# A change to a kernel

A Trainium2 kernel in raw Bass. Each change is traced through the code before it is run; then its result is given, and at the end why.

## The inputs

From the reference program:

~~~python
kernel_name = 'mk_audio_tower_d1_tok_audfeat768_r4_9b4633'
~~~

The reference program's inputs, by name, type and shape:

~~~text
x: float32 [32, 125, 192]
L0_attn_W_down: float32 [192, 192]
L0_attn_b_down: float32 [192]
L0_attn_Wq: float32 [192, 192]
L0_attn_Wk: float32 [192, 192]
L0_attn_Wv: float32 [192, 192]
L0_attn_Wo: float32 [192, 192]
L0_attn_W1: float32 [3, 64, 64]
L0_attn_b1: float32 [3, 1, 64]
L0_attn_ttt_g: float32 [3, 64]
L0_attn_ttt_b: float32 [3, 64]
L0_attn_lr_w: float32 [192, 3]
L0_attn_lr_b: float32 [3]
L0_attn_post_g: float32 [192]
L0_attn_post_b: float32 [192]
L0_attn_norm_g: float32 [192]
L0_attn_norm_b: float32 [192]
L0_attn_W_up: float32 [192, 192]
L0_attn_b_up: float32 [192]
L0_ffn_router_w: float32 [8, 192]
L0_ffn_probe_w: float32 [24, 192]
L0_ffn_router_emb: float32 [8, 24]
L0_ffn_fatigue: float32 [8]
L0_ffn_energy: float32 [8]
L0_ffn_w_fast1: float32 [8, 192, 768]
L0_ffn_w_slow1: float32 [8, 192, 768]
L0_ffn_h_fast1: float32 [8, 192, 768]
L0_ffn_m_gate1: float32 [8]
L0_ffn_b1: float32 [8, 768]
L0_ffn_w_fast2: float32 [8, 768, 192]
L0_ffn_w_slow2: float32 [8, 768, 192]
L0_ffn_h_fast2: float32 [8, 768, 192]
L0_ffn_m_gate2: float32 [8]
L0_ffn_b2: float32 [8, 192]
~~~

## The kernel

This version passes the check below. Parts that the changes do not touch are left out, as marked.

~~~python
from contextlib import ExitStack
import concourse.bass as bass
from concourse import mybir
from concourse.bass import IndirectOffsetOnAxis, ds
F32 = mybir.dt.float32
I32 = mybir.dt.int32
ALU = mybir.AluOpType
ACT = mybir.ActivationFunctionType
AX = mybir.AxisListType
def audio_tower_kernel(nc, io, out):
    B, T_IN, D = io["x"].shape
    SEG = 128
    S = SEG // 2
    H, HD = io["L0_attn_ttt_g"].shape
    E, _, HID = io["L0_ffn_w_fast1"].shape
    DR = io["L0_ffn_probe_w"].shape[0]
    P = 128
    NT = B * S // P
    R = B * H
    KB = D - P
    S_IN = (T_IN + 1) // 2
    BLK = 8
    NB = S // BLK
    G4 = 4
    NG = B * S // 512
    with ExitStack() as ctx:
        def sb(name, shape, dt=F32):
            return ctx.enter_context(nc.sbuf_tensor(name, shape, dt))
        def dram(name, shape, dt=F32):
            return nc.dram_tensor(name, shape, dt, kind="Internal").ap()
        sems = {}
        def sem(name):
            sems[name] = ctx.enter_context(nc.semaphore(name))
            return sems[name]
        arena = sb("arena", [P, 48128])
        at = 0
        def cut(n):
            nonlocal at
            at += n
            return arena[:, at - n:at]
        X = cut(NT * D)
        KQM = cut(R * 2 * S)
        GW = cut(R * HD)
        CC = cut(S * HD)
        MN = cut(S * 2 * BLK)
# ... lines 46 to 51 left out
        hTa = W2[:, 2 * NT * P:3 * NT * P]
        hTb = W2[0:KB + 1, 3 * NT * P:4 * NT * P]
        vk = W2[:, 0:NT * D].rearrange("p (i d) -> p i d", d=D)
        Wd = [GW[:, 0:D], GW[KB:P, D:2 * D]]
        Wkq = [GW[:, 384:768].rearrange("p (h c e) -> p h c e", h=H, c=2),
               GW[0:KB, 768:1152].rearrange("p (h c e) -> p h c e", h=H, c=2)]
        NQV = 2 * D + H
        Wqv = [GW[:, 1152:1152 + NQV], GW[0:KB + 1, 1152 + NQV:1152 + 2 * NQV]]
        qst = GW[:, 2048:2048 + 4 * D].rearrange("p (i d) -> p i d", d=D)
        xT_sb = [KQM[:, k * 2 * P:(k + 1) * 2 * P] for k in range(2)]
        Sm = [KQM[:, 512 + k * P:512 + (k + 1) * P] for k in range(2)]
        Ex = [KQM[:, 768 + k * P:768 + (k + 1) * P] for k in range(2)]
        ExT = [KQM[:, 1024 + k * P:1024 + (k + 1) * P] for k in range(2)]
        kqm = KQM.rearrange("p (r c t) -> p r c t", c=2, t=S)
        gw = GW.rearrange("p (r e) -> p r e", e=HD)
# ... lines 67 to 69 left out
        cc = CC[0:R, :].rearrange("p (t e) -> p t e", e=HD)
        PRS = sb("PRS", [P, 2 * 14 * HD])
        PR = [PRS[:, 14 * HD * k:14 * HD * (k + 1)].rearrange("p (n e) -> p n e", e=HD) for k in range(2)]
        Gst = sb("Gst", [R, 4, HD])
        U = sb("U", [R, 2, HD])
        JK = sb("JK", [R, HD])
        PG = sb("PG", [R, HD])
        PC = sb("PC", [R, HD])
        Wv_ = sb("Wv_", [R, HD])
        M2 = sb("M2", [R, 2, HD])
        MY = sb("MY", [R, 2, 2 * BLK])
        sc = sb("sc", [R, 8])
        usum = sb("usum", [R, 2])
        UC = sb("UC", [R, HD])
        y1 = sb("y1", [R, 2])
        eta96 = sb("eta96", [R, S])
# ... lines 86 to 88 left out
        ident = sb("ident", [P, P])
# ... lines 90 to 101 left out
        etal = sb("etal", [P, H, NT])
        etaT = CC[0:H * NT, NT * D:NT * D + P]
        w0h = sb("w0h", [HD, H, HD])
# ... lines 105 to 108 left out
        def tiles(region, at, n, w=D):
            return [region[:, at + w * k:at + w * (k + 1)] for k in range(n)]
        ZS = tiles(X, 0, 5)
        TN = tiles(X, 960, 2)
        XN = tiles(X, 1344, 3)
# ... lines 114 to 116 left out
        QR = tiles(MN, 512, 2)
# ... lines 118 to 120 left out
        SQ = PRS[:, 768:768 + D]
# ... lines 122 to 124 left out
        emb = sb("emb", [E, DR + 4])
        enT = sb("enT", [DR, E])
        rw = sb("rw", [E, D])
        pw = sb("pw", [DR, D])
        ones8 = sb("ones8", [E, P])
        dg8 = sb("dg8", [E, E])
        dgj = sb("dgj", [E, DR])
        Wr = sb("Wr", [P, 2, 2 * E + DR])
        NR = 2 * E + DR
        LG = CC[:, NT * D:NT * (D + NR)].rearrange("p (i n) -> p i n", n=NR)
# ... lines 135 to 139 left out
        KH = HID // P
# ... lines 141 to 143 left out
        TK = 2
        SLOTS = TK * B * S // P + E
        NI = NT * E
        ka = 0
        def kcut(n):
            nonlocal ka
            ka += n
            return KQM[:, ka - n:ka]
        def rv(n=E):
            return kcut(NT * n).rearrange("p (i e) -> p i e", e=n)
# ... lines 154 to 173 left out
        def gcut(n):
            nonlocal ga
            ga += n
            return GW[:, ga - n:ga]
# ... lines 178 to 185 left out
        XG = [gcut(2 * P) for k in range(4)]
        xgT = gcut(2 * P)
        RL = gcut(HID)
        HT2 = gcut(HID)
        YO = [gcut(D) for k in range(4)]
# ... lines 191 to 195 left out
        bank = [ctx.enter_context(nc.psum_tensor(f"bank{k}", [P, 512], F32)) for k in range(8)]
# ... lines 197 to 202 left out
        consts = sem("consts")
# ... lines 204 to 222 left out
        hmix_st = sem("hmix_st")
        xnT_done = sem("xnT_done")
        xnT_out = sem("xnT_out")
        hd_done = sem("hd_done")
# ... lines 227 to 229 left out
        k_out = sem("k_out")
        q_out = sem("q_out")
        qv_done = sem("qv_done")
        qt_out = sem("qt_out")
        vk_out = sem("vk_out")
        q_st = [sem(f"q_st{k}") for k in range(4)]
        eta_done = sem("eta_done")
        eta_out = sem("eta_out")
        gram_done = sem("gram_done")
        km_out = sem("km_out")
        qm_out = sem("qm_out")
# ... lines 241 to 243 left out
        w0_out = sem("w0_out")
        b0_out = sem("b0_out")
        gw_rep = sem("gw_rep")
        km_st = sem("km_st")
        mn_zero = sem("mn_zero")
        mn_in = sem("mn_in")
        mne_out = sem("mne_out")
        eta_in = sem("eta_in")
# ... lines 252 to 254 left out
        rt_prep = sem("rt_prep")
        rt_sq = sem("rt_sq")
        rt_mm = sem("rt_mm")
# ... lines 258 to 324 left out
        r_out = sem("r_out")
        my_out = sem("my_out")
        m2_out = sem("m2_out")
        pr_out = sem("pr_out")
        g_out = sem("g_out")
        g_in = [sem(f"g_in{k}") for k in range(4)]
        grp_done = sem("grp_done")
        far_done = sem("far_done")
        far_out = sem("far_out")
        a_in = [sem(f"a_in{t}") for t in range(BLK)]
        block = ctx.enter_context(nc.Block())
        SC = float(D) ** -0.5
        FAR0 = 9
        RD = {"nsq": 2, "cnt": 20, "d": 21, "B": 43}
        @block.gpsimd
        def _(eng):
            eng.memset(ident[:, :], 0.0).then_inc(consts, 1)
            eng.memset(maskbd[:, :], 0.0).then_inc(consts, 1)
            eng.memset(negc[:, :], -1.0).then_inc(consts, 1)
            eng.wait_ge(consts, 3)
            eng.affine_select(out=ident[:, :], in_=ident[:, :], compare_op=ALU.not_equal, fill=1.0,
                              base=0, pattern=[[-1, P]], channel_multiplier=1).then_inc(consts, 1)
            eng.wait_ge(consts, 4)
            eng.memset(maskbd[0:S, S:P], -1e30).then_inc(consts, 1)
            eng.memset(maskbd[S:P, 0:S], -1e30).then_inc(consts, 1)
            eng.wait_ge(consts, 6)
            eng.affine_select(out=negc[:, :], in_=negc[:, :], compare_op=ALU.is_ge, fill=0.0,
                              base=0, pattern=[[1, S]], channel_multiplier=-1).then_inc(consts, 1)
            eng.memset(MN, 0.0).then_inc(mn_zero, 1)
            eng.wait_ge(mn_zero, 1)
            eng.memset(W1B[KB:P, :], 0.0).then_inc(w1b_zero, 1)
            eng.wait_ge(w1b_zero, 1)
            na = 0
            for c in range(4):
                e2 = slice(2 * c, 2 * c + 2)
                eng.wait_ge(w_sc, 8 * (c + 1))
                for n in ("w_fast1", "h_fast1"):
                    w = io["L0_ffn_" + n]
                    eng.dma_start(w1a[:, e2, :], w[e2, 0:P, :].rearrange("e p n -> p e n"), accum_op=ALU.add).then_inc(w_acc, 16)
                    eng.dma_start(w1b[0:KB, e2, :], w[e2, P:D, :].rearrange("e p n -> p e n"), accum_op=ALU.add).then_inc(w_acc, 16)
                    na += 32
                    eng.wait_ge(w_acc, na)
# ... lines 367 to 375 left out
            def y_tile(i):
                k = i % 2
                eng.wait_ge(qr_in[k], 16 * (i // 2 + 1))
                eng.tensor_tensor(QR[k], QR[k], btok[:, :], ALU.add).then_inc(qb_out, 1)
                eng.wait_ge(zn_out, i + 1)
                eng.tensor_tensor(ZS[i % 5], ZS[i % 5], gtok[:, :], ALU.mult).then_inc(yg_out, 1)
                eng.wait_ge(yg_out, i + 1)
                eng.wait_ge(qb_out, i + 1)
                eng.tensor_tensor(ZS[i % 5], ZS[i % 5], QR[k], ALU.add).then_inc(y_out, 1)
# ... lines 385 to 405 left out
            def gather(s):
                if s >= 4:
                    eng.wait_ge(xgT_done, s - 3)
                eng.indirect_dma_start(out=XG[s % 4][:, 0:D], out_offset=None, in_=xn_d,
                                       in_offset=IndirectOffsetOnAxis(ap=idx[:, s:s + 1], axis=0)).then_inc(xg_in[s % 4], 16)
            def add(s):
                eng.wait_ge(yo_out, s + 1)
                if s >= 1:
                    eng.wait_ge(y_add, 16 * s)
                eng.indirect_dma_start(out=acc_d, out_offset=IndirectOffsetOnAxis(ap=idx[:, s:s + 1], axis=0), in_=YO[s % 4],
                                       in_offset=None, compute_op=ALU.add).then_inc(y_add, 16)
# ... lines 417 to 428 left out
        CONSTS = 7
        @block.sync
        def _(eng):
# ... lines 432 to 455 left out
            eng.dma_start(emb[:, 0:DR], io["L0_ffn_router_emb"]).then_inc(rt_in, 16)
            eng.dma_start(rw[:, :], io["L0_ffn_router_w"]).then_inc(rt_in, 16)
            eng.dma_start(pw[:, :], io["L0_ffn_probe_w"]).then_inc(rt_in, 16)
            for c, n in enumerate(("post_g", "post_b", "norm_g", "norm_b")):
                for k in range(2):
                    eng.dma_start(gcol[:, k, c:c + 1], io["L0_attn_" + n][KB * k:KB * k + P].rearrange("(k o) -> k o", o=1)).then_inc(rt_in, 16)
            for k in range(2):
                eng.dma_start(mg[:, k, :], io[f"L0_ffn_m_gate{k + 1}"].partition_broadcast(P)).then_inc(rt_in, 16)
            eng.dma_start(ebias[:, :], io["L0_ffn_energy"].partition_broadcast(P)).then_inc(rt_in, 16)
            eng.dma_start(fat[:, :], io["L0_ffn_fatigue"].partition_broadcast(P)).then_inc(rt_in, 16)
            eng.wait_ge(w1b_zero, 1)
            eng.dma_start(W1B[KB:KB + 1, :], io["L0_ffn_b1"].rearrange("e (o n) -> o (e n)", o=1)).then_inc(rt_in, 16)
            for c in range(4):
                e2 = slice(2 * c, 2 * c + 2)
                eng.dma_start(w1a[:, e2, :], io["L0_ffn_w_slow1"][e2, 0:P, :].rearrange("e p n -> p e n")).then_inc(w1_in, 16)
                eng.dma_start(w1b[0:KB, e2, :], io["L0_ffn_w_slow1"][e2, P:D, :].rearrange("e p n -> p e n")).then_inc(w1_in, 16)
            eng.wait_ge(h_out, NT)
            eng.dma_start(hmix_d.rearrange("(i p) d -> p i d", p=P), hmix).then_inc(hmix_st, 16)
            for i in range(NT):
                eng.wait_ge(qt_out, i + 1)
                eng.dma_start(q_d[i * P:(i + 1) * P, :], qst[:, i % 4, :]).then_inc(q_st[i % 4], 16)
            eng.wait_ge(hmix_st, 16)
            eng.wait_ge(eta_out, 1)
            eng.dma_start(eta96[:, :], etaT).then_inc(eta_in, 16)
            def spread(J):
                eng.wait_ge(far_out, 4 * (J + 1))
                if J >= 2:
                    eng.wait_ge(grp_done, BLK * (J - 1) + 6)
                for t in range(BLK):
                    eng.dma_start(ablk[J % 2][:, HD * t:HD * (t + 1)], far_sb[t:R:32, :]).then_inc(a_in[t], 16)
            for q in range(6):
                eng.wait_ge(km_out, 4 * (q + 1))
                eng.dma_start(km_d[:, 16 * q:16 * (q + 1), :], kqm[HD:P, 16 * q:16 * (q + 1), 0, :]).then_inc(km_st, 16)
                if 4 * q + 3 >= FAR0 > 4 * q - 1:
                    spread(0)
                if q == 2:
                    cdv = c_d.rearrange("(i p) d -> p i d", p=P)
                    for k in range(2):
# ... lines 494 to 500 left out
            eng.wait_ge(km_st, 16 * 6)
            eng.wait_ge(mn_zero, 1)
            for J in range(NB):
                n = min(2 * BLK, S - BLK * J)
                eng.dma_start(mn[:, BLK * J:BLK * (J + 1), 0:n],
                              km_d[BLK * J:BLK * (J + 1), :, BLK * J:BLK * J + n].rearrange("s r w -> r s w")).then_inc(mn_in, 16)
            for t in range(S):
                eng.wait_ge(g_out, t + 1)
                eng.dma_start(GW[HD + t:HD + t + 1, :], Gst[:, t % 4, :]).then_inc(g_in[t % 4], 16)
                J = t // BLK
                if t % BLK == 6 and J < NB - 1:
# ... lines 512 to 543 left out
        NW = 7 * 2 + 1 + 2
        @block.tensor
        def _(eng):
            eng.wait_ge(consts, CONSTS)
            def xT(i):
                eng.wait_ge(x_in[i // 4], 32)
                if i >= 2:
                    eng.wait_ge(xT_out, i - 1)
                eng.transpose(bank[i % 2][:, 0:P], xs[:, i, 0:P], ident[:, :])
                eng.transpose(bank[i % 2][:, P:2 * P], xs[:, i, KB:D], ident[:, :]).then_inc(xT_done, 1)
            def scores(i):
                eng.wait_ge(xT_out, i + 1)
                if i >= 2:
                    eng.wait_ge(mx_out, i - 1)
                ps = bank[2 + i % 2][:, 0:P]
                xa, xb = xT_sb[i % 2][:, 0:P], xT_sb[i % 2][KB:P, P:2 * P]
                eng.matmul(ps, xa, xa, start=True, stop=False)
                eng.matmul(ps, xb, xb, start=False, stop=True).then_inc(s_done, 1)
            def eT(i):
                eng.wait_ge(exp_out, i + 1)
                if i >= 2:
                    eng.wait_ge(eT_out, i - 1)
                eng.transpose(bank[4 + i % 2][:, 0:P], Ex[i % 2], ident[:, :]).then_inc(eT_done, 1)
            def mix(i):
                eng.wait_ge(eT_out, i + 1)
                if i >= 2:
                    eng.wait_ge(h_out, i - 1)
                eng.matmul(bank[6 + i % 2][:, 0:D], ExT[i % 2], xs[:, i, :], start=True, stop=True).then_inc(o_done, 1)
# ... lines 572 to 580 left out
            def xnT(i):
                eng.wait_ge(xn_out, i + 1)
                if i >= 2:
                    eng.wait_ge(xnT_out, i - 1)
                eng.transpose(bank[i % 2][:, 0:P], xs[:, i, 0:P], ident[:, :])
                eng.transpose(bank[i % 2][:, P:2 * P], xs[:, i, KB:D], ident[:, :]).then_inc(xnT_done, 1)
            def down(g):
                eng.wait_ge(xnT_out, 4 * (g + 1))
                if g == 0:
                    eng.wait_ge(w_in, 16 * NW)
                if g >= 1:
                    eng.wait_ge(hT_out, 2 * g)
                tiles = slice(4 * g, 4 * g + 4)
                for m, (a, b) in enumerate(((0, P), (P, D))):
                    ps = bank[2 + m][0:b - a, :]
                    eng.matmul(ps, Wd[0][:, a:b], xnTs[:, tiles, 0, :], start=True, stop=False)
                    eng.matmul(ps, Wd[1][:, a:b], xnTs[KB:P, tiles, 1, :], start=False, stop=True).then_inc(hd_done, 1)
            for i in range(NT):
                xnT(i)
                if i % 4 == 3:
                    down(i // 4)
            def kq(n):
                g, h = divmod(n, H)
                eng.wait_ge(hT_out, 2 * (g + 1))
                if n >= 2:
                    eng.wait_ge(k_out, n - 1)
                    eng.wait_ge(q_out, n - 1)
                cols = slice(512 * g, 512 * (g + 1))
                ps = bank[4 + n % 2]
                eng.matmul(ps[:, :], Wkq[0][:, h, :, :].rearrange("p c e -> p (c e)"), hTa[:, cols], start=True, stop=False)
                eng.matmul(ps[:, :], Wkq[1][:, h, :, :].rearrange("p c e -> p (c e)"), hTb[0:KB, cols], start=False, stop=True).then_inc(kq_done, 1)
            def qv(i):
                if i == 0:
                    eng.wait_ge(wprep, 4)
                if i >= 2:
                    eng.wait_ge(qt_out, i - 1)
                    eng.wait_ge(vk_out, i - 1)
                cols = slice(P * i, P * (i + 1))
                ps = bank[6 + i % 2][:, 0:NQV]
                eng.matmul(ps, hTa[:, cols], Wqv[0], start=True, stop=False)
                eng.matmul(ps, hTb[:, cols], Wqv[1], start=False, stop=True).then_inc(qv_done, 1)
            for g in range(NG):
                for h in range(H):
                    kq(H * g + h)
                for i in range(4 * g, 4 * g + 4):
                    qv(i)
            eng.wait_ge(vk_out, NT)
            eng.transpose(bank[0][0:H * NT, 0:P], etal[:, :, :].rearrange("p h i -> p (h i)"), ident[:, :]).then_inc(eta_done, 1)
            def grams(n):
                if n == 0:
                    eng.wait_ge(k_out, H * NG)
                    eng.wait_ge(q_out, H * NG)
                ps = bank[1 + n % 3]
                if n >= 3:
                    eng.wait_ge(qm_out, n - 2)
                for j in range(4):
                    mm = eng.matmul(ps[0:S, P * j:P * (j + 1)], kqm[0:HD, 4 * n + j, 0, :],
                                    kqm[0:HD, 4 * n + j, :, :].rearrange("p c t -> p (c t)"), start=True, stop=True)
                mm.then_inc(gram_done, 1)
            def far(J, part, span=16):
                K = HD + BLK * max(0, J - 1)
                for j in range(span * part, min(span * (part + 1), R)):
                    b, h = divmod(j, H)
                    row = 32 * h + b
                    if j % 24 == 0 and J >= 1:
                        eng.wait_ge(far_out, 4 * (J - 1) + j // 24 + 1)
                    mm = eng.matmul(bank[4 + b // 8][32 * h:32 * h + 32, HD * (b % 8):HD * (b % 8 + 1)],
                                    kqm[0:K, row, 0:2, :].rearrange("p c t -> p (c t)")[:, BLK * J:BLK * J + 32],
                                    gw[0:K, row, :], start=True, stop=True)
                    if j % 24 == 23:
                        mm.then_inc(far_done, 1)
            idr = ident[0:R, 0:R]
            def open_z(J):
                eng.matmul(bank[J % 2][0:R, :], idr, b0r[:, :].unsqueeze(1).broadcast_to([R, BLK, HD]),
                           start=True, stop=False, skip_group_check=True)
            eng.wait_ge(rt_prep, 5)
            eng.transpose(bank[6][0:DR, 0:E], emb[:, 0:DR], ident[0:E, 0:E]).then_inc(rt_mm, 1)
            for n in range(4):
                grams(n)
            eng.wait_ge(rt_prep, 6)
            for k in range(2):
                ch = slice(KB * k, KB * k + P)
                o = NR * k
                eng.matmul(bank[7][:, o:o + E], rw[:, ch], ident[0:E, 0:E], start=True, stop=False, skip_group_check=True)
                eng.matmul(bank[7][:, o:o + E], ones8[:, :], dg8[:, :], start=False, stop=True, skip_group_check=True)
                eng.matmul(bank[7][:, o + E:o + 2 * E], pw[:, ch], enT[:, :], start=True, stop=True, skip_group_check=True)
                eng.matmul(bank[7][:, o + 2 * E:o + NR], pw[:, ch], ident[0:DR, 0:DR], start=True, stop=True,
                           skip_group_check=True).then_inc(rt_mm, 1)
            for n in range(4, FAR0 + 1):
                grams(n)
            eng.wait_ge(gw_rep, 3)
            eng.wait_ge(rt_prep, 7)
            for part in range(6):
                far(0, part)
            for n in range(FAR0 + 1, R // 4):
                grams(n)
            eng.wait_ge(b0_out, 3)
            eng.wait_ge(eta_out, 1)
            open_z(0)
            for t in range(BLK):
                eng.wait_ge(a_in[t], 16)
            eng.matmul(bank[0][0:R, :], idr, ablk[0], start=False, stop=False, skip_group_check=True).then_inc(grp_done, 1)
            SPAN = 20
            for t in range(S - 2):
# ... lines 685 to 790 left out
            def x_T(s, k, g):
                eng.wait_ge(xg_in[k], 16 * (g + 1))
                eng.transpose(bank[4][:, 0:P], XG[k][:, 0:P], ident[:, :])
                eng.transpose(bank[4][:, P:2 * P], XG[k][:, P:2 * P], ident[:, :]).then_inc(xgT_done, 1)
            def layer1(s):
                e = eng.value_load(ex[0:1, ds(s, 1)], min_val=0, max_val=E - 1)
                eng.wait_ge(xgT_out, s + 1)
                for m in range(2):
                    ps = bank[m][:, 0:HID // 2]
                    o = HID // 2 * m
                    eng.matmul(ps, xgT[:, 0:P], W1A[:, ds(e * HID + o, HID // 2)], start=True, stop=False)
                    eng.matmul(ps, xgT[:, P:2 * P], W1B[:, ds(e * HID + o, HID // 2)], start=False, stop=True).then_inc(l1_done, 1)
            def layer2(s):
                e = eng.value_load(ex[0:1, ds(s, 1)], min_val=0, max_val=E - 1)
                if not (isinstance(s, int) and s == 0):
                    eng.wait_ge(yb_out, s)
                eng.wait_ge(hid_out, 2 * s + 2)
                for c in range(KH):
                    mm = eng.matmul(bank[7][:, 0:D], HT2[:, P * c:P * (c + 1)], W2[:, ds(e * (KH * D) + D * c, D)],
                                    start=c == 0, stop=c == KH - 1)
                mm.then_inc(l2_done, 1)
            def hid_T(s):
                eng.wait_ge(relu_out, 2 * s + 2)
                for c in range(KH):
                    mm = eng.transpose(bank[5 + c // 3][:, P * (c % 3):P * (c % 3 + 1)], RL[:, P * c:P * (c + 1)], ident[:, :])
                    if c % 3 == 2:
                        mm.then_inc(hid_done, 1)
            def slots(g, first, last):
                for k in range(4):
                    s = 4 * g + k
                    layer1(s)
                    if not (last and k == 3):
                        x_T(s + 1, (k + 1) % 4, g + (k + 1) // 4)
                    if not (first and k == 0):
                        layer2(s - 1)
                    hid_T(s)
# ... lines 827 to 833 left out
        def _(eng):
# ... lines 835 to 857 left out
            for i in range(NT):
                eng.wait_ge(xnT_done, i + 1)
                eng.activation(xnTs[:, i, :, :], bank[i % 2][:, 0:2 * P].rearrange("p (c t) -> p c t", c=2), ACT.Copy).then_inc(xnT_out, 1)
                if i % 4 == 3:
                    g = i // 4
                    cols = slice(512 * g, 512 * (g + 1))
                    eng.wait_ge(hd_done, 2 * g + 2)
                    eng.activation(hTa[:, cols], bank[2][:, :], ACT.Silu, bias=bdc[:, 0:1]).then_inc(hT_out, 1)
                    eng.activation(hTb[0:KB, cols], bank[3][0:KB, :], ACT.Silu, bias=bdc[0:KB, 1:2]).then_inc(hT_out, 1)
            for g in range(NG):
                for n in range(H * g, H * g + H):
                    h = n % H
                    eng.wait_ge(kq_done, n + 1)
                    eng.activation(kqm[0:HD, 32 * h + 8 * g:32 * h + 8 * g + 8, 0, :],
                                   bank[4 + n % 2][0:HD, :].rearrange("p (r t) -> p r t", t=S), ACT.Copy).then_inc(k_out, 1)
                for i in range(4 * g, 4 * g + 4):
                    eng.wait_ge(qv_done, i + 1)
                    if i >= 4:
                        eng.wait_ge(q_st[i % 4], 16 * (i // 4))
                    eng.activation(qst[:, i % 4, :], bank[6 + i % 2][:, 0:D], ACT.Copy).then_inc(qt_out, 1)
            eng.wait_ge(eta_done, 1)
            eng.activation(etaT, bank[0][0:H * NT, 0:P], ACT.Sigmoid).then_inc(eta_out, 1)
            eng.wait_ge(w0_out, 3)
            for k in range(4):
                eng.wait_ge(q_st[k], 16 * NT // 4)
            for h in range(H):
                eng.activation(gw[0:HD, 32 * h:32 * h + 32, :],
                               w0h[:, h, :].unsqueeze(1).broadcast_to([HD, 32, HD]), ACT.Copy).then_inc(gw_rep, 1)
            EV = [3, 4, 5, 6]
            def far_evac(J, k):
                eng.wait_ge(far_done, 4 * J + k + 1)
                if J >= 1:
                    for t in range(BLK):
                        eng.wait_ge(a_in[t], 16 * J)
                eng.activation(far_sb[:, 512 * k:512 * (k + 1)], bank[4 + k][0:R, :], ACT.Copy).then_inc(far_out, 1)
            for n in range(R // 4):
                eng.wait_ge(gram_done, n + 1)
                eng.activation(kqm[HD:P, 4 * n:4 * n + 4, 0, :],
                               bank[1 + n % 3][0:S, :].rearrange("p (r c t) -> p r c t", c=2, t=S)[:, :, 0, :],
                               ACT.Copy, scale=-1.0, bias=-1.0).then_inc(km_out, 1)
                if n == FAR0:
                    for k in range(4):
                        far_evac(0, k)
            HH = HID // 2
            pieces = []
            for e in range(E):
# ... lines 904 to 931 left out
            def sd(ready, n, k, i, eps, done):
                eng.wait_ge(ready, i + 1)
                eng.activation(mvs[:, k, i % 3, 2:3], mvs[:, k, i % 3, 1:2], ACT.Sqrt, bias=epsc[:, eps:eps + 1]).then_inc(done, 1)
# ... lines 935 to 973 left out
            def x_out(s):
                eng.wait_ge(xgT_done, s + 1)
                if not (isinstance(s, int) and s == 0):
                    eng.wait_ge(l1_done, 2 * s)
                eng.activation(xgT, bank[4][:, 0:2 * P], ACT.Copy).then_inc(xgT_out, 1)
            def square(s):
                if not (isinstance(s, int) and s == 0):
                    eng.wait_ge(l2_done, s)
                for m in range(2):
                    eng.wait_ge(hid_done, 2 * s + m + 1)
                    eng.activation(HT2[:, HH * m:HH * (m + 1)], bank[5 + m][:, 0:HH], ACT.Square).then_inc(hid_out, 1)
# ... lines 985 to 991 left out
        @block.vector
        def _(eng):
            eng.memset(X, 0.0).then_inc(x_zero, 1)
            for k in range(2):
                eng.memset(PR[k][:, :, :], 0.0)
            eng.memset(epsc[:, 1:2], 1e-6)
            eng.memset(epsc[:, 0:1], 1e-5).then_inc(wprep, 1)
            eng.memset(hTb[KB:KB + 1, :], 1.0).then_inc(wprep, 1)
            eng.memset(Wqv[1][KB:KB + 1, :], 0.0).then_inc(wprep, 1)
            for j in range(NT + 3):
                if 0 <= j - 1 < NT:
# ... lines 1003 to 1006 left out
                    if i == 0:
                        eng.wait_ge(consts, CONSTS)
                    eng.tensor_tensor_reduce(Sm[i % 2], bank[2 + i % 2][:, 0:P], maskbd[:, :], 1.0, -3e38,
                                             ALU.add, ALU.max, rowm[:, i:i + 1]).then_inc(mx_out, 1)
# ... lines 1011 to 1045 left out
            eng.wait_ge(rows_in, 16 * 7)
            eng.tensor_reduce(w0m[:, :], w0h[:, :, :], AX.X, ALU.add).then_inc(w0_out, 1)
            eng.tensor_reduce(b0m[:, 0:1], b0r[:, :], AX.X, ALU.add).then_inc(b0_out, 1)
            eng.tensor_tensor(g2r[:, :], g2r[:, :], g2r[:, :], ALU.mult)
            eng.wait_ge(w0_out, 1)
            eng.tensor_scalar(w0m[:, :], w0m[:, :], -1.0 / HD, None, ALU.mult).then_inc(w0_out, 1)
            eng.wait_ge(b0_out, 1)
            eng.tensor_scalar(b0m[:, 1:2], b0m[:, 0:1], -1.0 / HD, None, ALU.mult).then_inc(b0_out, 1)
            eng.wait_ge(w0_out, 2)
            eng.tensor_tensor(w0h[:, :, :], w0h[:, :, :], w0m[:, :].unsqueeze(2).broadcast_to([HD, H, HD]), ALU.add).then_inc(w0_out, 1)
            eng.wait_ge(b0_out, 2)
            eng.tensor_scalar(b0r[:, :], b0r[:, :], b0m[:, 1:2], None, ALU.add).then_inc(b0_out, 1)
            eng.wait_ge(w_in, 16 * NW)
            for a, n in ((0, P), (1, KB)):
                w = Wqv[a][0:n, D:2 * D].rearrange("p (h e) -> p h e", h=H)
                ins = eng.tensor_tensor(w, w, Wkq[a][:, :, 0, :], ALU.subtract)
            ins.then_inc(wprep, 1)
            for g in range(NG):
                for n in range(H * g, H * g + H):
                    h = n % H
                    eng.wait_ge(kq_done, n + 1)
                    eng.tensor_copy(kqm[0:HD, 32 * h + 8 * g:32 * h + 8 * g + 8, 1, :],
                                    bank[4 + n % 2][HD:P, :].rearrange("p (r t) -> p r t", t=S)).then_inc(q_out, 1)
                for i in range(4 * g, 4 * g + 4):
                    eng.wait_ge(qv_done, i + 1)
                    if i == 0:
                        eng.wait_ge(hd_done, 2 * NG)
                    eng.wait_ge(qt_out, i + 1)
                    eng.tensor_copy(etal[:, :, i], bank[6 + i % 2][:, 2 * D:NQV])
                    eng.tensor_tensor(vk[:, i, :], btok[:, :], bank[6 + i % 2][:, D:2 * D], ALU.subtract).then_inc(vk_out, 1)
            b0v = b0t[:, :].rearrange("p (h e) -> p h e", h=H)
            eng.wait_ge(vk_out, NT)
            for n in range(R // 4):
                eng.wait_ge(gram_done, n + 1)
                eng.wait_ge(km_out, n + 1)
                eng.scalar_tensor_tensor(kqm[HD:P, 4 * n:4 * n + 4, 1, :],
                                         bank[1 + n % 3][0:S, :].rearrange("p (r c t) -> p r c t", c=2, t=S)[:, :, 1, :],
                                         1.0, negc[:, :].unsqueeze(1).broadcast_to([S, 4, S]),
                                         ALU.add, ALU.mult).then_inc(qm_out, 1)
                if n < 4:
                    v = vk[:, 4 * n:4 * n + 4, :]
                    eng.tensor_tensor(v, v, gtok[:, :].unsqueeze(1).broadcast_to([P, 4, D]), ALU.mult).then_inc(c_chain, 1)
                elif n < 8:
                    q = n - 4
# ... lines 1090 to 1098 left out
                    eng.wait_ge(c_chain, 9)
                    eng.tensor_tensor(v, v, cmean[:, 24 * q:24 * q + 24].unsqueeze(2).broadcast_to([P, 24, HD]),
                                      ALU.subtract).then_inc(c_out, 1)
                if n == 1:
                    eng.wait_ge(rt_mm, 1)
                    eng.tensor_copy(enT[:, :], bank[6][0:DR, 0:E]).then_inc(rt_prep, 1)
                if n == 5:
                    eng.wait_ge(rt_mm, 3)
                    eng.tensor_copy(Wr[:, :, :].rearrange("p c n -> p (c n)"), bank[7][:, 0:2 * NR]).then_inc(rt_prep, 1)
                if n == 12:
                    eng.wait_ge(c_out, 2)
                    eng.tensor_reduce(cmean[:, 0:H], b0v, AX.X, ALU.add).then_inc(b0t_out, 1)
# ... lines 1111 to 1113 left out
                if n == 14:
                    eng.wait_ge(b0t_out, 2)
                    eng.tensor_tensor(b0v, b0v, cmean[:, 0:H].unsqueeze(2).broadcast_to([P, H, HD]), ALU.subtract).then_inc(b0t_out, 1)
            eng.wait_ge(eta_in, 16)
            eng.tensor_scalar(eta96[:, :], eta96[:, :], 1.0 / HD, None, ALU.mult).then_inc(mne_out, 1)
            eng.wait_ge(mne_out, 1)
            eng.wait_ge(mn_in, 16 * NB)
            eng.tensor_tensor(mn, mn, eta96[:, :].unsqueeze(2).broadcast_to([R, S, 2 * BLK]), ALU.mult).then_inc(mne_out, 1)
            eng.wait_ge(mne_out, 2)
            eng.wait_ge(c_in, 16 * H)
            def z_next(t):
                J, i = divmod(t, BLK)
                z = bank[J % 2][0:R, HD * i:HD * (i + 1)]
                eng.wait_ge(grp_done, max(1, t))
                if t == 0:
                    eng.tensor_scalar(U[:, 0, :], z, 1.0, None, ALU.mult, ALU.add, accum_out=usum[:, 0:1]).then_inc(u_out, 1)
                    return
                ip = (t - 1) % BLK
                eng.wait_ge(m2_out, t)
                eng.scalar_tensor_tensor(U[:, t % 2, :], M2[:, (t - 1) % 2, :], MY[:, (t - 1) % 2, ip + 1:ip + 2], z,
                                         ALU.mult, ALU.add, accum_out=usum[:, t % 2:t % 2 + 1]).then_inc(u_out, 1)
# ... lines 1135 to 1174 left out
            def inv(k, i):
                nri[0] += 1
                eng.reciprocal(mvs[:, k, i % 3, 3:4], mvs[:, k, i % 3, 2:3]).then_inc(ri_out, 1)
                eng.wait_ge(ri_out, nri[0])
                return mvs[:, k, i % 3, 0:1], mvs[:, k, i % 3, 3:4]
            nst = [0]
            def stat(k, i, src, done):
                nst[0] += 1
                eng.bn_stats(s6[:, k, :], src).then_inc(st_a, 1)
                eng.wait_ge(st_a, nst[0])
                eng.bn_aggr(mvs[:, k, i % 3, 0:2], s6[:, k, :]).then_inc(done, 1)
# ... lines 1186 to 1243 left out
            def step(ins):
                nd[0] += 1
                ins.then_inc(rt_dve, 1)
                eng.wait_ge(rt_dve, nd[0])
            def bc(t, n=E):
                return t.unsqueeze(2).broadcast_to([P, NT, n])
# ... lines 1250 to 1320 left out
            def relu(s):
                for m in range(2):
                    eng.wait_ge(l1_done, 2 * s + m + 1)
                    if m == 0 and not (isinstance(s, int) and s == 0):
                        eng.wait_ge(hid_done, 2 * s)
                    eng.tensor_scalar(RL[:, HID // 2 * m:HID // 2 * (m + 1)], bank[m][:, 0:HID // 2], 0.0, None, ALU.max).then_inc(relu_out, 1)
            def y_evac(s, k, g):
                e = eng.value_load(ex[0:1, ds(s, 1)], min_val=0, max_val=E - 1)
                if not (isinstance(g, int) and g == 0):
                    eng.wait_ge(y_add, 64 * g)
                eng.wait_ge(l2_done, s + 1)
                eng.tensor_tensor(YO[k], bank[7][:, 0:D], b2r[:, ds(e * D, D)], ALU.add).then_inc(yb_out, 1)
                eng.wait_ge(yb_out, s + 1)
                eng.tensor_scalar(YO[k], YO[k], gates[:, ds(s, 1)], None, ALU.mult).then_inc(yo_out, 1)
            def results(g, last):
                for k in range(4):
                    if not (last and k == 3):
                        relu(4 * g + k + 1)
                    y_evac(4 * g + k, k, g)
# ... lines 1340 to 1345 left out
def kernel(**inputs):
# ... lines 1347 to 1351 left out
    for name, a in inputs.items():
        a = np.ascontiguousarray(a)
        arrays["in_" + name] = a
        io[name] = nc.dram_tensor("in_" + name, a.shape, mybir.dt.from_np(a.dtype), kind="ExternalInput").ap()
    B, T, D = inputs["x"].shape
    out = nc.dram_tensor("out_0", (B, (T + 3) // 4 * 2, D), F32, kind="ExternalOutput").ap()
# ... lines 1358 to 1361 left out
~~~

## The check

Each version is built for the chip and then run in the instruction-level simulator with its race detector on. The run must end, and the outputs must be finite and agree with the reference within bounds. A version can fail by a data race, a semaphore race, a deadlock, NaN or inf, wrong values, a read of memory that it has not written, or a refusal by the build. The simulator fills memory that was never written with NaN and refuses most reads of bytes that still belong to an earlier tile. The race detector takes semaphore waits and drains, with what follows from them, as order. Queue order serves between TensorE's matmuls and transposes, except in the row-tile case below; on another engine it does not order a compute instruction's write after an earlier compute instruction's read, whatever the distance. It also counts as data races, when nothing orders them, two engines on one PSUM bank and 32-partition quadrant, reads included; two matmuls from different row tiles of one tiling mode into one bank and quadrant; and two Pool instructions in which different Q7 cores both read or both write the same 16 partitions, the cores being counted from each operand's start partition. A wait on an engine's compute instruction covers its earlier compute instructions. Most reads of SBUF or PSUM bytes last written under another tensor's name are refused, padding included.

## Change 1, to the kernel above

~~~diff
--- before.py
+++ after.py
@@ -52,12 +52,8 @@
         hTa = W2[:, 2 * NT * P:3 * NT * P]
         hTb = W2[0:KB + 1, 3 * NT * P:4 * NT * P]
         vk = W2[:, 0:NT * D].rearrange("p (i d) -> p i d", d=D)
-        Wd = [GW[:, 0:D], GW[KB:P, D:2 * D]]
-        Wkq = [GW[:, 384:768].rearrange("p (h c e) -> p h c e", h=H, c=2),
-               GW[0:KB, 768:1152].rearrange("p (h c e) -> p h c e", h=H, c=2)]
-        NQV = 2 * D + H
-        Wqv = [GW[:, 1152:1152 + NQV], GW[0:KB + 1, 1152 + NQV:1152 + 2 * NQV]]
-        qst = GW[:, 2048:2048 + 4 * D].rearrange("p (i d) -> p i d", d=D)
+        Wd = [MN[:, 0:D], MN[KB:P, D:2 * D]]
+        qst = X[:, 0:4 * D].rearrange("p (i d) -> p i d", d=D)
         xT_sb = [KQM[:, k * 2 * P:(k + 1) * 2 * P] for k in range(2)]
         Sm = [KQM[:, 512 + k * P:512 + (k + 1) * P] for k in range(2)]
         Ex = [KQM[:, 768 + k * P:768 + (k + 1) * P] for k in range(2)]
@@ -70,6 +66,10 @@
         cc = CC[0:R, :].rearrange("p (t e) -> p t e", e=HD)
         PRS = sb("PRS", [P, 2 * 14 * HD])
         PR = [PRS[:, 14 * HD * k:14 * HD * (k + 1)].rearrange("p (n e) -> p n e", e=HD) for k in range(2)]
+        Wkq = [PRS[:, 0:2 * D].rearrange("p (h c e) -> p h c e", h=H, c=2),
+               PRS[0:KB, 2 * D:4 * D].rearrange("p (h c e) -> p h c e", h=H, c=2)]
+        NQV = 2 * D + H
+        Wqv = [PRS[:, 4 * D:4 * D + NQV], PRS[0:KB + 1, 4 * D + NQV:4 * D + 2 * NQV]]
         Gst = sb("Gst", [R, 4, HD])
         U = sb("U", [R, 2, HD])
         JK = sb("JK", [R, HD])
@@ -325,6 +325,7 @@
         r_out = sem("r_out")
         my_out = sem("my_out")
         m2_out = sem("m2_out")
+        pr_zero = sem("pr_zero")
         pr_out = sem("pr_out")
         g_out = sem("g_out")
         g_in = [sem(f"g_in{k}") for k in range(4)]
@@ -334,7 +335,6 @@
         a_in = [sem(f"a_in{t}") for t in range(BLK)]
         block = ctx.enter_context(nc.Block())
         SC = float(D) ** -0.5
-        FAR0 = 9
         RD = {"nsq": 2, "cnt": 20, "d": 21, "B": 43}
         @block.gpsimd
         def _(eng):
@@ -350,10 +350,16 @@
             eng.wait_ge(consts, 6)
             eng.affine_select(out=negc[:, :], in_=negc[:, :], compare_op=ALU.is_ge, fill=0.0,
                               base=0, pattern=[[1, S]], channel_multiplier=-1).then_inc(consts, 1)
-            eng.memset(MN, 0.0).then_inc(mn_zero, 1)
-            eng.wait_ge(mn_zero, 1)
+            eng.wait_ge(consts, 7)
             eng.memset(W1B[KB:P, :], 0.0).then_inc(w1b_zero, 1)
             eng.wait_ge(w1b_zero, 1)
+            eng.wait_ge(w0_out, 3)
+            for h in range(H):
+                eng.tensor_copy(gw[0:HD, 32 * h:32 * h + 32, :],
+                                w0h[:, h, :].unsqueeze(1).broadcast_to([HD, 32, HD])).then_inc(gw_rep, 1)
+            eng.wait_ge(gw_rep, 3)
+            eng.wait_ge(hd_done, 2 * NG)
+            eng.memset(MN, 0.0).then_inc(mn_zero, 1)
             na = 0
             for c in range(4):
                 e2 = slice(2 * c, 2 * c + 2)
@@ -474,20 +480,19 @@
             for i in range(NT):
                 eng.wait_ge(qt_out, i + 1)
                 eng.dma_start(q_d[i * P:(i + 1) * P, :], qst[:, i % 4, :]).then_inc(q_st[i % 4], 16)
-            eng.wait_ge(hmix_st, 16)
-            eng.wait_ge(eta_out, 1)
-            eng.dma_start(eta96[:, :], etaT).then_inc(eta_in, 16)
             def spread(J):
                 eng.wait_ge(far_out, 4 * (J + 1))
                 if J >= 2:
                     eng.wait_ge(grp_done, BLK * (J - 1) + 6)
                 for t in range(BLK):
                     eng.dma_start(ablk[J % 2][:, HD * t:HD * (t + 1)], far_sb[t:R:32, :]).then_inc(a_in[t], 16)
+            spread(0)
+            eng.wait_ge(hmix_st, 16)
+            eng.wait_ge(eta_out, 1)
+            eng.dma_start(eta96[:, :], etaT).then_inc(eta_in, 16)
             for q in range(6):
                 eng.wait_ge(km_out, 4 * (q + 1))
                 eng.dma_start(km_d[:, 16 * q:16 * (q + 1), :], kqm[HD:P, 16 * q:16 * (q + 1), 0, :]).then_inc(km_st, 16)
-                if 4 * q + 3 >= FAR0 > 4 * q - 1:
-                    spread(0)
                 if q == 2:
                     cdv = c_d.rearrange("(i p) d -> p i d", p=P)
                     for k in range(2):
@@ -599,6 +604,18 @@
                 xnT(i)
                 if i % 4 == 3:
                     down(i // 4)
+            eng.wait_ge(rt_prep, 5)
+            eng.transpose(bank[6][0:DR, 0:E], emb[:, 0:DR], ident[0:E, 0:E]).then_inc(rt_mm, 1)
+            def router():
+                eng.wait_ge(rt_prep, 6)
+                for k in range(2):
+                    ch = slice(KB * k, KB * k + P)
+                    o = NR * k
+                    eng.matmul(bank[7][:, o:o + E], rw[:, ch], ident[0:E, 0:E], start=True, stop=False, skip_group_check=True)
+                    eng.matmul(bank[7][:, o:o + E], ones8[:, :], dg8[:, :], start=False, stop=True, skip_group_check=True)
+                    eng.matmul(bank[7][:, o + E:o + 2 * E], pw[:, ch], enT[:, :], start=True, stop=True, skip_group_check=True)
+                    eng.matmul(bank[7][:, o + 2 * E:o + NR], pw[:, ch], ident[0:DR, 0:DR], start=True, stop=True,
+                               skip_group_check=True).then_inc(rt_mm, 1)
             def kq(n):
                 g, h = divmod(n, H)
                 eng.wait_ge(hT_out, 2 * (g + 1))
@@ -622,17 +639,17 @@
             for g in range(NG):
                 for h in range(H):
                     kq(H * g + h)
+                if g == 0:
+                    router()
+                    eng.wait_ge(rt_prep, 7)
                 for i in range(4 * g, 4 * g + 4):
                     qv(i)
-            eng.wait_ge(vk_out, NT)
-            eng.transpose(bank[0][0:H * NT, 0:P], etal[:, :, :].rearrange("p h i -> p (h i)"), ident[:, :]).then_inc(eta_done, 1)
             def grams(n):
+                ps = bank[n % 4]
                 if n == 0:
-                    eng.wait_ge(k_out, H * NG)
-                    eng.wait_ge(q_out, H * NG)
-                ps = bank[1 + n % 3]
-                if n >= 3:
-                    eng.wait_ge(qm_out, n - 2)
+                    eng.wait_ge(eta_out, 1)
+                if n >= 4:
+                    eng.wait_ge(qm_out, n - 3)
                 for j in range(4):
                     mm = eng.matmul(ps[0:S, P * j:P * (j + 1)], kqm[0:HD, 4 * n + j, 0, :],
                                     kqm[0:HD, 4 * n + j, :, :].rearrange("p c t -> p (c t)"), start=True, stop=True)
@@ -642,6 +659,11 @@
                 for j in range(span * part, min(span * (part + 1), R)):
                     b, h = divmod(j, H)
                     row = 32 * h + b
+                    if j == 0 and J == 0:
+                        eng.wait_ge(qt_out, NT)
+                        eng.wait_ge(vk_out, NT)
+                        eng.wait_ge(k_out, H * NG)
+                        eng.wait_ge(q_out, H * NG)
                     if j % 24 == 0 and J >= 1:
                         eng.wait_ge(far_out, 4 * (J - 1) + j // 24 + 1)
                     mm = eng.matmul(bank[4 + b // 8][32 * h:32 * h + 32, HD * (b % 8):HD * (b % 8 + 1)],
@@ -653,29 +675,16 @@
             def open_z(J):
                 eng.matmul(bank[J % 2][0:R, :], idr, b0r[:, :].unsqueeze(1).broadcast_to([R, BLK, HD]),
                            start=True, stop=False, skip_group_check=True)
-            eng.wait_ge(rt_prep, 5)
-            eng.transpose(bank[6][0:DR, 0:E], emb[:, 0:DR], ident[0:E, 0:E]).then_inc(rt_mm, 1)
-            for n in range(4):
-                grams(n)
-            eng.wait_ge(rt_prep, 6)
-            for k in range(2):
-                ch = slice(KB * k, KB * k + P)
-                o = NR * k
-                eng.matmul(bank[7][:, o:o + E], rw[:, ch], ident[0:E, 0:E], start=True, stop=False, skip_group_check=True)
-                eng.matmul(bank[7][:, o:o + E], ones8[:, :], dg8[:, :], start=False, stop=True, skip_group_check=True)
-                eng.matmul(bank[7][:, o + E:o + 2 * E], pw[:, ch], enT[:, :], start=True, stop=True, skip_group_check=True)
-                eng.matmul(bank[7][:, o + 2 * E:o + NR], pw[:, ch], ident[0:DR, 0:DR], start=True, stop=True,
-                           skip_group_check=True).then_inc(rt_mm, 1)
-            for n in range(4, FAR0 + 1):
-                grams(n)
             eng.wait_ge(gw_rep, 3)
-            eng.wait_ge(rt_prep, 7)
             for part in range(6):
                 far(0, part)
-            for n in range(FAR0 + 1, R // 4):
+            eng.wait_ge(vk_out, NT)
+            eng.transpose(bank[0][0:H * NT, 0:P], etal[:, :, :].rearrange("p h i -> p (h i)"), ident[:, :]).then_inc(eta_done, 1)
+            for n in range(R // 4):
                 grams(n)
             eng.wait_ge(b0_out, 3)
             eng.wait_ge(eta_out, 1)
+            eng.wait_ge(pr_zero, 2)
             open_z(0)
             for t in range(BLK):
                 eng.wait_ge(a_in[t], 16)
@@ -875,14 +884,6 @@
                     if i >= 4:
                         eng.wait_ge(q_st[i % 4], 16 * (i // 4))
                     eng.activation(qst[:, i % 4, :], bank[6 + i % 2][:, 0:D], ACT.Copy).then_inc(qt_out, 1)
-            eng.wait_ge(eta_done, 1)
-            eng.activation(etaT, bank[0][0:H * NT, 0:P], ACT.Sigmoid).then_inc(eta_out, 1)
-            eng.wait_ge(w0_out, 3)
-            for k in range(4):
-                eng.wait_ge(q_st[k], 16 * NT // 4)
-            for h in range(H):
-                eng.activation(gw[0:HD, 32 * h:32 * h + 32, :],
-                               w0h[:, h, :].unsqueeze(1).broadcast_to([HD, 32, HD]), ACT.Copy).then_inc(gw_rep, 1)
             EV = [3, 4, 5, 6]
             def far_evac(J, k):
                 eng.wait_ge(far_done, 4 * J + k + 1)
@@ -890,14 +891,17 @@
                     for t in range(BLK):
                         eng.wait_ge(a_in[t], 16 * J)
                 eng.activation(far_sb[:, 512 * k:512 * (k + 1)], bank[4 + k][0:R, :], ACT.Copy).then_inc(far_out, 1)
+            for k in range(4):
+                eng.wait_ge(q_st[k], 16 * NT // 4)
+            for k in range(4):
+                far_evac(0, k)
+            eng.wait_ge(eta_done, 1)
+            eng.activation(etaT, bank[0][0:H * NT, 0:P], ACT.Sigmoid).then_inc(eta_out, 1)
             for n in range(R // 4):
                 eng.wait_ge(gram_done, n + 1)
                 eng.activation(kqm[HD:P, 4 * n:4 * n + 4, 0, :],
-                               bank[1 + n % 3][0:S, :].rearrange("p (r c t) -> p r c t", c=2, t=S)[:, :, 0, :],
+                               bank[n % 4][0:S, :].rearrange("p (r c t) -> p r c t", c=2, t=S)[:, :, 0, :],
                                ACT.Copy, scale=-1.0, bias=-1.0).then_inc(km_out, 1)
-                if n == FAR0:
-                    for k in range(4):
-                        far_evac(0, k)
             HH = HID // 2
             pieces = []
             for e in range(E):
@@ -992,8 +996,6 @@
         @block.vector
         def _(eng):
             eng.memset(X, 0.0).then_inc(x_zero, 1)
-            for k in range(2):
-                eng.memset(PR[k][:, :, :], 0.0)
             eng.memset(epsc[:, 1:2], 1e-6)
             eng.memset(epsc[:, 0:1], 1e-5).then_inc(wprep, 1)
             eng.memset(hTb[KB:KB + 1, :], 1.0).then_inc(wprep, 1)
@@ -1060,12 +1062,17 @@
                 w = Wqv[a][0:n, D:2 * D].rearrange("p (h e) -> p h e", h=H)
                 ins = eng.tensor_tensor(w, w, Wkq[a][:, :, 0, :], ALU.subtract)
             ins.then_inc(wprep, 1)
+            eng.wait_ge(rt_mm, 1)
+            eng.tensor_copy(enT[:, :], bank[6][0:DR, 0:E]).then_inc(rt_prep, 1)
             for g in range(NG):
                 for n in range(H * g, H * g + H):
                     h = n % H
                     eng.wait_ge(kq_done, n + 1)
                     eng.tensor_copy(kqm[0:HD, 32 * h + 8 * g:32 * h + 8 * g + 8, 1, :],
                                     bank[4 + n % 2][HD:P, :].rearrange("p (r t) -> p r t", t=S)).then_inc(q_out, 1)
+                if g == 0:
+                    eng.wait_ge(rt_mm, 3)
+                    eng.tensor_copy(Wr[:, :, :].rearrange("p c n -> p (c n)"), bank[7][:, 0:2 * NR]).then_inc(rt_prep, 1)
                 for i in range(4 * g, 4 * g + 4):
                     eng.wait_ge(qv_done, i + 1)
                     if i == 0:
@@ -1075,11 +1082,14 @@
                     eng.tensor_tensor(vk[:, i, :], btok[:, :], bank[6 + i % 2][:, D:2 * D], ALU.subtract).then_inc(vk_out, 1)
             b0v = b0t[:, :].rearrange("p (h e) -> p h e", h=H)
             eng.wait_ge(vk_out, NT)
+            eng.wait_ge(qv_done, NT)
+            for k in range(2):
+                eng.memset(PR[k][:, :, :], 0.0).then_inc(pr_zero, 1)
             for n in range(R // 4):
                 eng.wait_ge(gram_done, n + 1)
                 eng.wait_ge(km_out, n + 1)
                 eng.scalar_tensor_tensor(kqm[HD:P, 4 * n:4 * n + 4, 1, :],
-                                         bank[1 + n % 3][0:S, :].rearrange("p (r c t) -> p r c t", c=2, t=S)[:, :, 1, :],
+                                         bank[n % 4][0:S, :].rearrange("p (r c t) -> p r c t", c=2, t=S)[:, :, 1, :],
                                          1.0, negc[:, :].unsqueeze(1).broadcast_to([S, 4, S]),
                                          ALU.add, ALU.mult).then_inc(qm_out, 1)
                 if n < 4:
@@ -1099,12 +1109,6 @@
                     eng.wait_ge(c_chain, 9)
                     eng.tensor_tensor(v, v, cmean[:, 24 * q:24 * q + 24].unsqueeze(2).broadcast_to([P, 24, HD]),
                                       ALU.subtract).then_inc(c_out, 1)
-                if n == 1:
-                    eng.wait_ge(rt_mm, 1)
-                    eng.tensor_copy(enT[:, :], bank[6][0:DR, 0:E]).then_inc(rt_prep, 1)
-                if n == 5:
-                    eng.wait_ge(rt_mm, 3)
-                    eng.tensor_copy(Wr[:, :, :].rearrange("p c n -> p (c n)"), bank[7][:, 0:2 * NR]).then_inc(rt_prep, 1)
                 if n == 12:
                     eng.wait_ge(c_out, 2)
                     eng.tensor_reduce(cmean[:, 0:H], b0v, AX.X, ALU.add).then_inc(b0t_out, 1)
~~~

### Trace

1. Hunks in order.
- Views: `Wd` moves from GW to MN, `qst` to `X[:, 0:4*D]`, `Wkq` and `Wqv` to PRS.
- New semaphore `pr_zero`; `FAR0` is removed.
- Pool: the MN memset moves behind `hd_done`; Pool makes the three `gw` copies.
- Sync: `spread(0)` moves before the `eta96` DMA and the km loop.
- PE: the `enT` transpose and `router()` move beside kq (banks 6, 7); `grams` rotates over `bank[n % 4]`; far(0) precedes the eta transpose and grams; `pr_zero` is waited before `open_z(0)`.
- ACT: the gw copies go, far_evac(0) moves first, the gram reads follow the new banks.
- DVE: PR memsets move after qv; the `enT` and `Wr` copies move early; the gram reads follow the new banks.

2. Sizes. The input shapes and the definitions at the top of the kernel give D=192, H=3, HD=64, NT=16, B=32, R=96, S=64, NG=4. PRS has 2*14*64 = 1792 columns. `Wkq` takes 768 and `Wqv` takes 2*387 = 774, ending at 1542. It fits. `Wd` takes 384 of MN's 1024, `qst` 768 of X's 3072. No allocation grows.

3. Does `qst` overwrite data still needed? It covers xs tiles 0 to 3. PE reads xs last in `xnT`, all before `qv(0)`, and ACT writes `qst` after `qv_done`, which covers PE's earlier instructions. Slot reuse waits for `q_st[i % 4]` at `16 * (i // 4)`: tile 4 waits 16, tile 15 waits 48. Any other reader of xs is in left-out lines.

4. `Wd` in MN: `down` is read by PE up to `hd_done` 8; Pool waits `hd_done, 2 * NG` = 8 and then zeroes MN. Sync waits `mn_zero` before the mn DMAs. The DMA fill came before through `w_in`. Closed. `Wd[1]` starts at partition 64, as does `xnTs[KB:P]`.

5. `Wkq`, `Wqv` in PRS: the old early PR memsets are removed, so they cannot clobber the weights. The new ones follow `qv_done, NT` = 16 and the last kq is earlier on PE. DVE's own subtraction into `Wqv` was consumed by those matmuls, via `wprep` 4. Closed.

6. Can Pool's new waits deadlock? Pool waits `w0_out` 3, which DVE raises after `rows_in`; DVE needs consts 7, already given. `w1b_zero` is also given first, so Sync can pass. The copies write GW partitions 0 to 63, from SBUF to SBUF, legal for Pool. No weight view is left in GW, and `gw_rep` 3 gates far(0). No cycle.

7. Router order. PE waits `rt_prep` 5 and transposes to bank 6; DVE copies `enT` (6) before its first q copy. kq(0), kq(1) run; kq(2) needs k_out 1 and q_out 1, both reachable. Router writes bank 7 after 6; DVE copies `Wr` after its third q copy, giving 7; then PE starts qv(0) in bank 6. The first five increments are left out. They cannot sit on Pool behind `w_acc`: all printed Pool lines before it lack them. Nor can they follow DVE's `rows_in` wait, whose printed lines hold none. No cycle appears in the printed lines.

8. far(0) writes banks 4 to 7. At j=0 it waits `qt_out` 16, `vk_out` 16, `k_out` 12, `q_out` 12, covering every reader of those banks. It reads `kqm[0:64]` and `gw[0:64]`, both ready. ACT evacuates it before waiting for `eta_done`, while PE continues to the eta transpose; `spread(0)` needs only `far_out` 4. The placement of `far_sb` and `ablk` is left out. No deadlock.

9. grams entry. Bank 0: the eta transpose is read by ACT, and grams(0) waits `eta_out` 1. Bank 1's last use was xnT(15), covered by down's `xnT_out` 16. Banks 2 and 3 were read before `hT_out` 8, waited by kq. Closed.

10. grams rotation. grams(4) returns to bank 0 and waits `qm_out` 1; grams(12) waits 9, after gram 8; grams(23) waits 20, after gram 19. DVE waits `km_out, n + 1` before its own read, so `qm_out` also covers ACT's read. Inside the loop all is ordered.

11. Rotation exit: who clears bank 0 before `open_z(0)`? The gram loop has R//4 = 24 trips, and bank 0 is used by n = 0, 4, 8, 12, 16, 20. The readers of gram 20 are ACT's `bank[n % 4][0:S, :]` activation (`km_out` 21) and DVE's `scalar_tensor_tensor` (`qm_out` 21). The old rotation `bank[1 + n % 3]` never touched bank 0, so `open_z(0)` formerly needed only `eta_out`.

12. PE's waits from gram 20 to `open_z(0)` are: grams(21) `qm_out` 18, grams(22) 19, grams(23) 20, then `b0_out` 3, `eta_out` 1, `pr_zero` 2. `qm_out` 20 means grams 0 to 19 are done. `b0_out` and `pr_zero` were raised by DVE before its gram loop; `eta_out` by ACT before its gram loop. None implies `qm_out` 21 or `km_out` 21.

13. Does something else bring it indirectly? The `a_in` waits come after `open_z(0)`, and `spread(0)` depends only on `far_out`, raised before grams. So no chain exists. `open_z(0)` writes `bank[0][0:96]` with `start=True`, overlapping partitions 0 to 63 of all 512 gram columns. The Trainium skill's PSUM page states that a TensorE write against a VectorE or ScalarE read in one bank and quadrant is a collision that hardware does not arbitrate. Here the bytes are also the same.

14. The schedule makes it close: after `qm_out` 20, PE has only gram 23's four matmuls before the opener, while DVE starts reading gram 20 at that same point. The missing order is present whatever the timing.

15. Remaining places. `PR` zeroing before the recurrence is on DVE itself and announced by `pr_zero`. The `eta96` DMA still waits `eta_out`. Neither mends step 12.

16. Weighing: the `qst`, `Wd`, PRS and router moves close. The certain fault is the unordered pair of `open_z(0)`'s bank 0 write and the ACT and DVE reads of gram 20. Lost gram values could follow, but the detector should meet the race first. The forecast is a data race on PSUM bank 0.

Verdict before the run: it fails with a data race (chance of passing: 4 in 100).

### Result

The version failed with a data race.

~~~text
PsumBankConflict: PSUM bank conflict (core 0): PE WRITE(bank0) and the earlier Activation READ(bank0) both use PSUM bank 0, partitions 0-31, and nothing orders them: the earlier instruction is Activation instruction #128 and engine PE is only synchronized with Activation instructions through #127.
Prior Instruction I-4933 : ACT Activation wait:S[gram_done]>=21 out=[dt.float32@arena_set+3093504:[[48128, 64], [128, 4], [1, 64]]] in=[dt.float32@bank0_set:[[512, 64], [128, 4], [1, 64]], -1, -1, 0] func=ActivationFunctionType.Copy  update:S[km_out]++1
Current Instruction I-1724 :  PE Matmult wait:S[pr_zero]>=2 out=[dt.float32@bank0_set:[[512, 96], [1, 512]]] in=[dt.float32@b0r_set:[[64, 96], [0, 8], [1, 64]], dt.float32@ident_set:[[128, 96], [1, 96]]] start_tensor_calc=True stop_tensor_calc=False tile_size=(128, 128) tile_position=(0, 0) 
~~~

## Trying a fix

Steps 11 to 13 found it: the PE write is `open_z(0)`, behind `pr_zero` 2, and the Activation read, started by `gram_done` 21, is gram 20's. PE is synchronized only through Activation #127. Waiting for all `qm_out` increments orders both readers, and gram 21's on bank 1.

~~~diff
--- before.py
+++ after.py
@@ -686,4 +686,5 @@
             eng.wait_ge(eta_out, 1)
             eng.wait_ge(pr_zero, 2)
+            eng.wait_ge(qm_out, R // 4)
             open_z(0)
             for t in range(BLK):
~~~

DVE waits `km_out` n + 1 before each read, so `qm_out` 24 puts every ACT and DVE gram read before the opener. The count is reachable: 24 trips raise it once each, and no printed wait in that loop needs `grp_done`. A deadlock is unlikely. The remaining risk is a hidden fault later, since the moved views share X, MN and PRS with lines left out. A pass is likely. Chance of passing: 86 in 100.

The patched version passed the check.

The run confirms the order before `open_z(0)` and shows no deadlock in the simulator; the patched version was not run on a chip. The patch cures the fault. Bank 0 alone needs `qm_out` 21; waiting for 24 gives up any overlap of the opener with the readers of grams 21 to 23. That the later bank 1 opener needed this wait is unproven, as its lines are left out. The rest of change 1 stays.

## Why change 1 failed

The rule is from the message and the PSUM page: two engines may not use one PSUM bank and quadrant unordered. In the passing kernel `bank[1 + n % 3]` kept grams off bank 0, and `eta_out` covered its sigmoid reader.

A chip is exposed too: the Trainium skill's PSUM page has such an overlap raise a collision error and return wrong reads, and the opener can also overwrite unread gram values. Whether the timing meets on a chip is not run.

The trace in hindsight. The forecast of the trace was right, and by the real cause. Steps 11 to 13 decided it, and they hold. The message confirms the ACT half of the pair; the DVE half follows from the code.

Step 7 rested on left-out lines: the first five `rt_prep` increments are not printed. Its Pool argument does not follow, because their absence from the printed Pool lines before `w_acc` says nothing about the left-out lines behind it. Its claim that they cannot "follow DVE's `rows_in` wait" was inferred from the DVE lines printed from that wait on, which hold none before the `enT` copy.

The patched version's pass shows that no deadlock arises there in the simulator. It also supports the closures on `qst`, `Wd`, PRS and the `gw` copies, since that version keeps them all.

To carry over. When a change alters a PSUM bank rotation, list the last user of every bank in the new rotation and check that the next writer after the loop is ordered after that user's readers, by its own wait or by a chain; here the in-loop wait stops at `n - 3`, which leaves the last four grams uncovered.
